# A change to a kernel

A Trainium2 kernel in raw Bass. Each change is traced through the code before it is run; then its result is given, and at the end why.

## The inputs

From the reference program:

~~~python
kernel_name = 'mk_gnn_preln_d1_gnn_r8_3109e3'
_drawn_inputs = setup_inputs
def setup_inputs(seed: int=0):
    np.random.seed(seed)
    _w = jnp.asarray
    def _rec_inputs():
        import jax
        import jax.numpy as jnp
        _gk = jax.random.key(seed)
        x = -0.0003713 + 1 * jax.random.normal(jax.random.fold_in(_gk, 1), (6250, 256), jnp.float32)
        _s = jax.random.randint(jax.random.fold_in(_gk, 2), (100000,), 0, 6250, jnp.int32)
        _d = jax.random.randint(jax.random.fold_in(_gk, 3), (100000,), 0, 6250, jnp.int32)
        _loop = jnp.arange(6250, dtype=jnp.int32)
        src = jnp.concatenate([_s, _d, _loop])
        dst = jnp.concatenate([_d, _s, _loop])
        _o = jnp.argsort(dst, stable=True)
        src = src[_o]
        dst = dst[_o]
        edge_attr_65 = 0.000166551 + 1.00014 * jax.random.normal(jax.random.fold_in(_gk, 11), (206250, 65), jnp.float32)
        return (x, src, dst, edge_attr_65)
    x, src, dst, edge_attr_65 = _rec_inputs()
    def _L0_gnn_setup():
        import jax, jax.numpy as jnp
        import numpy as np
        N_NODES = 6250
        N_EDGES = 100000
        D = 256
        F_EDGE = 64
        LN_EPS = 1e-05
        key = jax.random.key(seed)
        ks = jax.random.split(key, 12)
        s = 0.05
        return {'x': jax.random.normal(ks[0], (N_NODES, D), jnp.float32), 'edge_index': jax.random.randint(ks[1], (2, N_EDGES), 0, N_NODES, jnp.int64), 'edge_attr': jax.random.normal(ks[2], (N_EDGES, F_EDGE + 1), jnp.float32), 'W_e1': jax.random.normal(ks[3], (D, F_EDGE), jnp.float32) * s, 'b_e1': jnp.zeros((D,), jnp.float32), 'W_e2': jax.random.normal(ks[4], (D, D), jnp.float32) * s, 'b_e2': jnp.zeros((D,), jnp.float32), 'W_le': jax.random.normal(ks[5], (D, D), jnp.float32) * s, 'b_le': jnp.zeros((D,), jnp.float32), 'W_g1': jax.random.normal(ks[6], (D, D), jnp.float32) * s, 'b_g1': jnp.zeros((D,), jnp.float32), 'ln_g': jnp.ones((D,), jnp.float32), 'ln_b': jnp.zeros((D,), jnp.float32), 'W_g2': jax.random.normal(ks[7], (D, D), jnp.float32) * s, 'b_g2': jnp.zeros((D,), jnp.float32)}
    _L0_gnn_all = _L0_gnn_setup()
    _L0_gnn_in = {k: v for k, v in _L0_gnn_all.items() if k in ('W_e1', 'b_e1', 'W_e2', 'b_e2', 'W_le', 'b_le', 'W_g1', 'b_g1', 'ln_g', 'ln_b', 'W_g2', 'b_g2')}
    del _L0_gnn_all
    return {'x': x, 'src': src, 'dst': dst, 'edge_attr_65': edge_attr_65, 'L0_gnn_W_e1': _L0_gnn_in['W_e1'], 'L0_gnn_b_e1': _L0_gnn_in['b_e1'], 'L0_gnn_W_e2': _L0_gnn_in['W_e2'], 'L0_gnn_b_e2': _L0_gnn_in['b_e2'], 'L0_gnn_W_le': _L0_gnn_in['W_le'], 'L0_gnn_b_le': _L0_gnn_in['b_le'], 'L0_gnn_W_g1': _L0_gnn_in['W_g1'], 'L0_gnn_b_g1': _L0_gnn_in['b_g1'], 'L0_gnn_ln_g': _L0_gnn_in['ln_g'], 'L0_gnn_ln_b': _L0_gnn_in['ln_b'], 'L0_gnn_W_g2': _L0_gnn_in['W_g2'], 'L0_gnn_b_g2': _L0_gnn_in['b_g2']}
def setup_inputs(seed=0):
    import zlib
    import numpy as np
    out = dict(_drawn_inputs(seed))
    spreads = {'L0_gnn_b_e1': (0.0, 2.0),
     'L0_gnn_b_e2': (0.0, 0.445),
     'L0_gnn_b_le': (0.0, 0.1),
     'L0_gnn_b_g1': (0.0, 2.0),
     'L0_gnn_ln_g': (1.0, 0.2),
     'L0_gnn_ln_b': (0.0, 0.1),
     'L0_gnn_b_g2': (0.0, 0.1)}
    factors = {'edge_attr_65': 4.079, 'L0_gnn_W_e1': 4.893}
    for name, (base, spread) in spreads.items():
        noise = np.random.default_rng([zlib.crc32(name.encode()), seed]).standard_normal(out[name].shape)
        drawn = base * np.exp(spread * noise) if base else spread * noise
        out[name] = jnp.asarray(drawn.astype(out[name].dtype))
    for name, factor in factors.items():
        out[name] = (out[name] * factor).astype(out[name].dtype)
    return out
~~~

## The kernel

This version passes the check below. Parts that the changes do not touch are left out, as marked.

~~~python
import concourse.bass as bass
from concourse import mybir
from contextlib import ExitStack
F32 = mybir.dt.float32
F32R = mybir.dt.float32r
I32 = mybir.dt.int32
ALU = mybir.AluOpType
ACT = mybir.ActivationFunctionType
AX = mybir.AxisListType
N = 6250
E = 206250
D = 256
F = 64
EPS = 1e-05
P = 128
NT = 49
NP = NT * P
LAST = N - (NT - 1) * P
ST = 125
NS = E // ST
TILES = (E + P - 1) // P
FULL = E // P
TAIL = E - FULL * P
UNITS = TILES // 4
GU = 7
GROUPS = (UNITS + GU - 1) // GU
GE = GU * 4 * P
TOP = NP - P
NR = 3
NX = 4
NW = 1
NM = 4
FUSE = 7
SPLIT = 9
EDGES = 1
LATE = 8
FIRST = 8
ASIDE = 4
COUNT = 12
OWN = 9
HOLD = 2
NXT = 3
TILE_AFTER = {g: 6 * ((g - 3) // GU) + (g - 3) % GU for g in range(3, GROUPS) if (g - 3) % GU < GU - 1}
NEED = 8
NODE_GROUPS = [(4 * g, min(4, NT - 4 * g)) for g in range((NT + 3) // 4)]
def gnn(nc, x, src, dst, src_m, dst_m, pol_m, pol, first, attrT, W_e1T, b_e1, b_e1r, W_e2, b_e2, W_leT, b_le,
        W_g1T, b_g1, ln_g, ln_b, W_g2T, b_g2, out):
    ctx = ExitStack()
    with ctx:
        tables = nc.dram_tensor("gather_table", [NP, D], F32, kind="Internal").ap()
        aggd = nc.dram_tensor("aggregate_table", [NP + P, D], F32, kind="Internal").ap()
        def sb(name, shape, dt=F32, c=ctx):
            return c.enter_context(nc.sbuf_tensor(name, shape, dt))
        def sem(name, c=ctx):
            return c.enter_context(nc.semaphore(name))
        bank = [ctx.enter_context(nc.psum_tensor(f"bank{i}", [P, 512], F32)) for i in range(8)]
# ... lines 57 to 127 left out
            def weights(eng):
                for dst_ap, src_ap in loads:
                    eng.dma_start(dst_ap, src_ap).then_inc(s_w, 16)
            def indices(eng):
                eng.wait_ge(s_z, 3)
                for dst_ap, src_ap in edges:
                    eng.dma_start(dst_ap, src_ap).then_inc(s_i, 16)
# ... lines 135 to 149 left out
            def fuse(eng):
                eng.wait_ge(s_w, 16 * len(loads))
                for k in range(2):
                    for m in range(2):
                        eng.matmul(bank[0][:, D * k:D * k + D], we2[:, m, P * k:P * k + P], wle[:, m, :],
                                   start=(m == 0), stop=(m == 1))
                for m in range(2):
                    last = eng.matmul(bank[1][:, 0:D], be2[:, m:m + 1].broadcast_to([P, P]), wle[:, m, :],
                                      start=(m == 0), stop=(m == 1))
                last.then_inc(s_c, 1)
            def count_bad(eng):
                eng.wait_ge(s_bad, 1)
                eng.wait_ge(s_m, 6)
                eng.matmul(bank[6][0:1, D:D + 1], bad[:, 0:1], ones[:, 0:1], start=True, stop=True).then_inc(s_f, 1)
            n = [0]
            def link(eng, ins):
                n[0] += 1
                ins.then_inc(s_v, 1)
                eng.wait_ge(s_v, n[0])
# ... lines 169 to 210 left out
                link(eng, eng.tensor_scalar(gt[:, :], gt[:, :], 0.01, None, ALU.add))
                yield
            def aside(eng):
                eng.memset(low2[:, :], 0.0)
                eng.tensor_copy(need[:, 3:GROUPS], need_i[:, :, :].rearrange("p a b -> p (a b)")[:, 0:GROUPS - 3])
                yield
                link(eng, eng.tensor_copy(g1r[0:1, :], bg1[:, :]))
                eng.tensor_tensor(g1r[32:33, :], bg1[:, :], g1r[0:1, :].bitcast(F32), ALU.subtract)
                yield
                link(eng, eng.tensor_copy(g2r[0:1, :], bg2[:, :]))
                eng.tensor_tensor(g2r[32:33, :], bg2[:, :], g2r[0:1, :].bitcast(F32), ALU.subtract).then_inc(s_gb, 1)
                yield
                eng.tensor_reduce(low2[:, 0:1], slot[:, 0:FULL], axis=AX.X, op=ALU.max)
                yield
                link(eng, eng.tensor_tensor(need[:, 3:GROUPS], base[:, 3:GROUPS], need[:, 3:GROUPS], ALU.subtract))
                eng.tensor_reduce(low2[:, 4:5], need[:, 3:GROUPS], axis=AX.X, op=ALU.min)
                yield
                eng.tensor_reduce(low2[:, 1:2], slot[:, 0:FULL], axis=AX.X, op=ALU.min)
                yield
                eng.tensor_copy(low2[0:TAIL, 2:3], slot[0:TAIL, FULL:TILES])
                link(eng, eng.tensor_copy(low2[0:TAIL, 3:4], slot[0:TAIL, FULL:TILES]))
                yield
                link(eng, eng.tensor_scalar(low2[:, 0:4:2], low2[:, 0:4:2], 0.0, None, ALU.is_gt))
                eng.tensor_scalar(low2[:, 4:5], low2[:, 4:5], 0.0, None, ALU.is_lt)
                link(eng, eng.tensor_scalar(low2[:, 1:4:2], low2[:, 1:4:2], float(1 - P), None, ALU.is_lt))
                eng.tensor_reduce(bad[:, 0:1], low2[:, :], axis=AX.X, op=ALU.max).then_inc(s_bad, 1)
                yield
            def flag(eng):
                eng.wait_ge(s_f, 1)
                eng.tensor_copy(flag_i[:, :], bank[6][0:1, D:D + 1]).then_inc(s_fl, 1)
            return {"weights": weights, "indices": indices, "gpsimd": gpsimd, "fuse": fuse, "count_bad": count_bad,
                    "vector": vector, "edges": slots_and_gates, "aside": aside, "flag": flag, "s_i": s_i, "n_i": 16 * len(edges), "s_w": s_w,
                    "n_w": 16 * len(loads)}
        s_x = [sem(f"s_x{i}") for i in range(len(NODE_GROUPS))]
        def nodes(c, tag, s_o1, s_o, again, cx):
            h = sb(f"h{tag}", [P, 2, 4, D], F32, c)
            nb = sb(f"nb{tag}", [P, NT], F32, c)
            x_sb = sb(f"x_sb{tag}", [P, NT, D], F32, cx)
            G = len(NODE_GROUPS)
            s_z = sem(f"s_z{tag}", c)
            s_bl = sem(f"s_bl{tag}", c)
            s_st = sem(f"s_st{tag}", c)
            s_ag = sem(f"s_ag{tag}", c)
            s_sq = sem(f"s_sq{tag}", c)
            s_rs = sem(f"s_rs{tag}", c)
            s_n = sem(f"s_n{tag}", c)
            s_h = sem(f"s_h{tag}", c)
            s_hb = sem(f"s_hb{tag}", c)
            s_t = sem(f"s_t{tag}", c)
            s_e = sem(f"s_e{tag}", c)
            s_id = sem(f"s_id{tag}", c)
            def loads(eng):
                for g, (t, n) in enumerate(NODE_GROUPS[:-1]):
                    eng.dma_start(x_sb[:, t:t + n, :],
                                  x[t * P:(t + n) * P, :].rearrange("(t p) d -> p t d", p=P)).then_inc(s_x[g], 16)
                    if g == 0:
                        eng.dma_start(ble[:, :], b_le[None, :].broadcast_to([P, D])).then_inc(s_bl, 16)
                eng.wait_ge(s_z, 1)
                eng.dma_start(x_sb[0:LAST, NT - 1, :], x[(NT - 1) * P:N, :]).then_inc(s_x[-1], 16)
            def stores(eng):
                for g, (t, n) in enumerate(NODE_GROUPS):
                    eng.wait_ge(s_hb, g + 1)
                    eng.dma_start(tables[t * P:(t + n) * P, :].rearrange("(t p) d -> p t d", p=P),
                                  x_sb[:, t:t + n, :]).then_inc(s_o1 if g < FIRST else s_o, 16)
                    yield g
            def vector(eng):
                eng.memset(x_sb[96:P, NT - 1, :], 0.0).then_inc(s_z, 1)
                def finish_group(g):
                    t, n = NODE_GROUPS[g]
                    eng.wait_ge(s_sq, g + 1)
                    eng.reciprocal(rs[:, t:t + n], rs[:, t:t + n]).then_inc(s_rs, 1)
                    eng.wait_ge(s_rs, g + 1)
                    eng.scalar_tensor_tensor(out=nb[:, t:t + n], in0=mv[:, t:t + n, 0], scalar=-1.0,
                                             in1=rs[:, t:t + n], op0=ALU.mult, op1=ALU.mult).then_inc(s_n, 1)
                for s in range(G + 1):
                    if s < G:
                        t, n = NODE_GROUPS[s]
                        eng.wait_ge(s_x[s], 16 * (again + 1))
                        for k in range(t, t + n):
                            last = eng.bn_stats(st[:, k, :], x_sb[:, k, :])
                        last.then_inc(s_st, 1)
                        eng.wait_ge(s_st, s + 1)
                        for k in range(t, t + n):
                            last = eng.bn_aggr(mv[:, k, :], st[:, k, :])
                        last.then_inc(s_ag, 1)
                    if s == 0:
                        finish_group(0)
                    if s >= 2:
                        finish_group(s - 1)
                    yield s
            def scalar(eng):
                def evacuate(g):
                    t, n = NODE_GROUPS[g]
                    eng.wait_ge(s_t, g + 1)
                    for k in range(2):
                        last = eng.copy(aggT[:, k, t * P:(t + n) * P], bank[4 + 2 * (g % 2) + k][:, 0:n * P])
                    last.then_inc(s_e, 1)
                eng.wait_ge(s_id, 3)
                def root(g):
                    t, n = NODE_GROUPS[g]
                    eng.wait_ge(s_ag, g + 1)
                    eng.activation(rs[:, t:t + n], mv[:, t:t + n, 1], ACT.Sqrt, bias=eps[:, 0:1]).then_inc(s_sq, 1)
                root(0)
                for g, (t, n) in enumerate(NODE_GROUPS):
                    if 2 <= g + 1 < G:
                        root(g + 1)
                    eng.wait_ge(s_n, g + 1)
                    if g >= 2:
                        eng.wait_ge(s_hb, g - 1)
                        eng.wait_ge(s_t, g - 1)
                    for j in range(n):
                        last = eng.activation(h[:, g % 2, j, :], x_sb[:, t + j, :], ACT.Relu,
                                              bias=nb[:, t + j:t + j + 1], scale=rs[:, t + j:t + j + 1])
                    last.then_inc(s_h, 1)
                    if g == 0:
                        root(1)
                    if 1 <= g < G - HOLD:
                        evacuate(g - 1)
                    yield g
                for g in range(G - HOLD - 1, G):
                    evacuate(g)
            def gpsimd(eng):
                eng.memset(eps[:, :], EPS).then_inc(s_id, 1)
                eng.memset(ident[:, :], 0.0).then_inc(s_id, 1)
                eng.wait_ge(s_id, 2)
                eng.affine_select(out=ident[:, :], in_=ident[:, :], compare_op=ALU.not_equal, fill=1.0,
                                  base=0, pattern=[[-1, P]], channel_multiplier=1).then_inc(s_id, 1)
                eng.wait_ge(s_bl, 16)
                for g, (t, n) in enumerate(NODE_GROUPS):
                    eng.wait_ge(s_h, g + 1)
                    for j in range(n):
                        last = eng.tensor_tensor(x_sb[:, t + j, :], h[:, g % 2, j, :], ble[:, :], ALU.add)
                    last.then_inc(s_hb, 1)
                    yield g
            def tensor(eng):
                eng.wait_ge(s_id, 3)
                for g, (t, n) in enumerate(NODE_GROUPS):
                    eng.wait_ge(s_h, g + 1)
                    if g >= 2:
                        eng.wait_ge(s_e, g - 1)
                    for j in range(n):
                        for k in range(2):
                            last = eng.transpose(bank[4 + 2 * (g % 2) + k][:, j * P:j * P + P],
                                                 h[:, g % 2, j, k * P:k * P + P], ident[:, :])
                    last.then_inc(s_t, 1)
                    yield g
            return {"loads": loads, "stores": stores, "vector": vector, "scalar": scalar, "gpsimd": gpsimd,
                    "tensor": tensor, "h": h, "s_e": s_e, "s_hb": s_hb, "s_id": s_id}
        s_oa = sem("s_oa")
        s_o1 = sem("s_o1")
        s_wg = sem("s_wg")
        s_wt = sem("s_wt")
        s_sl = sem("s_sl")
        s_gb = sem("s_gb")
        s_fl = sem("s_fl")
        r_load = [sem(f"r_load{i}") for i in range(NR)]
        r_one = sem("r_one")
        r_rh = sem("r_rh")
        r_rl = sem("r_rl")
        r_l1 = sem("r_l1")
        n_o = sem("n_o")
        early = ExitStack()
        raw = sb("raw", [P, NR, 1024], F32, early)
        rhi = sb("rhi", [P, NM, 512], F32R, early)
        rlo = sb("rlo", [P, NM, 512], F32R, early)
        def part(u):
            return raw[:, (u // 2) % NR, 512 * (u % 2):512 * (u % 2) + 512]
        def loaded(eng, u):
            eng.wait_ge(r_load[(u // 2) % NR], 32 * ((u // 2) // NR + 1))
        def load_raw(eng, n):
            w = min(1024, E - 1024 * n)
            for r in (0, F):
                eng.dma_start(raw[r:r + F, n % NR, 0:w], attrT[1:1 + F, 1024 * n:1024 * n + w]).then_inc(r_load[n % NR], 16)
        def raw_high(eng, u):
            loaded(eng, u)
            if u >= NM:
                eng.wait_ge(r_l1, 2 * (u - NM) + 2)
            eng.copy(rhi[:, u % NM, :], part(u)).then_inc(r_rh, 1)
        def raw_low(eng, u):
            loaded(eng, u)
            eng.wait_ge(r_rh, u + 1)
            eng.tensor_tensor(rlo[F:P, u % NM, :], part(u)[F:P], rhi[F:P, u % NM, :].bitcast(F32),
                              ALU.subtract).then_inc(r_rl, 1)
        def nodes_again():
            with ExitStack() as c:
                s_ob = sem("s_ob", c)
                b = nodes(c, "b", s_ob, s_ob, 1, c)
                block = c.enter_context(nc.Block())
                @block.sync
                def _(eng):
                    b["loads"](eng)
                    for _ in b["stores"](eng):
                        pass
                    eng.wait_ge(s_ob, 16 * len(NODE_GROUPS))
                @block.scalar
                def _(eng):
                    for _ in b["scalar"](eng):
                        pass
                @block.gpsimd
                def _(eng):
                    for _ in b["gpsimd"](eng):
                        pass
                @block.tensor
                def _(eng):
                    for _ in b["tensor"](eng):
                        pass
                @block.vector
                def _(eng):
                    for _ in b["vector"](eng):
                        pass
        def edge_path():
            with ExitStack() as c:
                a = setup(c)
                mhl = sb("mhl", [P, 2, 4, 2, D], F32R, c)
                mh = mhl[:, :, :, 0, :]
                ml = mhl[:, :, :, 1, :]
                with ExitStack() as cx:
                    b = nodes(c, "a", s_o1, s_oa, 0, cx)
                hh = sb("hh", [P, 2, 2, 512], F32R, c)
                hl = sb("hl", [P, 2, 2, 512], F32R, c)
                oh = sb("oh", [P, 3, 4, P], F32R, c)
                xt = sb("xt", [P, NXT, D], F32, c)
                sb("apart", [P, D], F32, c)
                agw = sb("agw", [P, 2, D], F32, c)
                hn = sb("hn", [P, 2, D], F32, c)
                rt = sb("rt", [P, 2, 2, P], F32, c)
                hx = sb("hx", [P, NX, 4, D], F32, c)
                away = b["h"][:, 1, :, :].rearrange("p (a b) (c d) -> p a (b c) d", a=2, c=2)
                r_hx = [sem(f"r_hx{i}", c) for i in range(4 * NX)]
                r_hh = sem("r_hh", c)
                r_hl = sem("r_hl", c)
                r_l2 = sem("r_l2", c)
                r_sd = sem("r_sd", c)
                r_t = sem("r_t", c)
                r_mh = sem("r_mh", c)
                r_ml = sem("r_ml", c)
                r_oh = sem("r_oh", c)
                r_aw = sem("r_aw", c)
                r_sg = sem("r_sg", c)
                r_ev = sem("r_ev", c)
                n_x = [sem(f"n_x{i}", c) for i in range(NXT)]
                n_up = sem("n_up", c)
                n_st = sem("n_st", c)
                n_ag = sem("n_ag", c)
                n_sq = sem("n_sq", c)
                n_rs = sem("n_rs", c)
                n_hn = sem("n_hn", c)
                n_tu = sem("n_tu", c)
                n_rt = sem("n_rt", c)
                n_dn = sem("n_dn", c)
                n_y = sem("n_y", c)
                r_tr = sem("r_tr", c)
                r_ad = sem("r_ad", c)
                LA = [bank[0], bank[1]]
                LB = [bank[2], bank[3], bank[4], bank[5]]
                SG = [bank[6], bank[7]]
                def after(t):
                    return min(GU * (t // 6) + t % 6 + 3, GROUPS - 1)
                def home(t):
                    return LA[0] if t == NT - 1 else SG[after(t) % 2]
                def rows(t):
                    return LAST if t == NT - 1 else P
                def seeds(u):
                    return u - 1 + u // 2
                block = c.enter_context(nc.Block())
                @block.sync
                def _(eng):
                    def x_load(t):
                        if t >= NXT:
                            eng.wait_ge(n_o, 16 * (t - NXT + 1))
                        eng.dma_start(xt[0:rows(t), t % NXT, :], x[t * P:t * P + rows(t), :]).then_inc(n_x[t % NXT], 16)
                    def store(t):
                        eng.wait_ge(n_y, t + 1)
                        eng.dma_start(out[t * P:t * P + rows(t), :], xt[0:rows(t), t % NXT, :]).then_inc(n_o, 16)
                    b["loads"](eng)
                    a["weights"](eng)
                    load_raw(eng, 0)
                    for g in b["stores"](eng):
                        if g == EDGES:
                            a["indices"](eng)
                        if g == LATE:
                            load_raw(eng, 1)
                    load_raw(eng, 2)
                    eng.dma_start(wg1[:, :, :], W_g1T.rearrange("(k p) n -> p k n", p=P)).then_inc(s_wg, 16)
                    eng.dma_start(wg2[:, :, :], W_g2T.rearrange("(k p) n -> p k n", p=P)).then_inc(s_wg, 16)
                    eng.wait_ge(s_o1, 16 * FIRST)
                    for t in range(NXT):
                        x_load(t)
                    place = {(GU * g + 23) // 2: t for g, t in TILE_AFTER.items()}
                    done = 0
                    for n in range(NR, (UNITS + 1) // 2):
                        eng.wait_ge(r_rl, 2 * (n - NR) + 2)
                        load_raw(eng, n)
                        if n in place:
                            done = place[n] + 1
                            if done >= 2:
                                x_load(done + 1)
                            store(done - 1)
                    for t in range(done, NT):
                        if t >= 1 and t + 2 < NT:
                            x_load(t + 2)
                        store(t)
                @block.gpsimd
                def _(eng):
                    a["gpsimd"](eng)
                    for _ in b["gpsimd"](eng):
                        pass
                    eng.wait_ge(a["s_i"], a["n_i"])
                    eng.wait_ge(s_o1, 16 * FIRST)
                    eng.wait_ge(s_oa, 16 * (len(NODE_GROUPS) - FIRST))
                    for u in range(UNITS):
                        if u >= NX and u % NW == 0:
                            eng.wait_ge(r_t, 2 * (u + NW - 1 - NX) + 2)
                        for j in range(4):
                            t = 4 * u + j
                            eng.indirect_dma_start(out=hx[:, u % NX, j, :], out_offset=None, in_=tables,
                                                   in_offset=bass.IndirectOffsetOnAxis(ap=sidx[:, t:t + 1], axis=0)
                                                   ).then_inc(r_hx[t % (4 * NX)], 16)
                @block.scalar
                def _(eng):
                    def hidden_high(u):
                        if u >= 2:
                            eng.wait_ge(r_l2, 2 * (u - 2) + 2)
                        for k in range(2):
                            eng.wait_ge(r_l1, 2 * u + k + 1)
                            eng.activation(hh[:, u % 2, k, :], LA[k][:, :], ACT.Relu).then_inc(r_hh, 1)
                    def seed(u):
                        eng.wait_ge(r_ml, 2 * (u - 2) + 2)
                        for q in range(u % 2, 2):
                            eng.copy(LB[(2 * u + q) % 4][:, :].rearrange("p (j n) -> p j n", j=2),
                                     c2[:, :].rearrange("p (a n) -> p a n", a=1).broadcast_to([P, 2, D])).then_inc(r_sd, 1)
                    def message_high(u, q):
                        if u >= 2:
                            eng.wait_ge(r_sg, u - 1)
                        eng.wait_ge(r_t, 2 * u + q + 1)
                        eng.activation(mh[:, u % 2, 2 * q:2 * q + 2, :],
                                       LB[(2 * u + q) % 4][:, :].rearrange("p (j n) -> p j n", j=2),
                                       ACT.Relu).then_inc(r_mh, 1)
                    def onehot(u):
                        if u >= 2:
                            eng.wait_ge(r_oh, u - 1)
                        for j in range(4):
                            t = 4 * u + j
                            last = eng.activation(away[:, u % 2, j, :], iota[:, :], ACT.Abs, bias=slot[:, t:t + 1])
                        last.then_inc(r_aw, 1)
                    def onehot_end(u):
                        eng.wait_ge(r_aw, u + 1)
                        if u >= 3:
                            eng.wait_ge(r_sg, u - 2)
                        eng.activation(oh[:, u % 3, :, :], away[:, u % 2, :, :], ACT.Relu, bias=1.0,
                                       scale=-1.0).then_inc(r_oh, 1)
                    def window_out(g):
                        eng.wait_ge(r_sg, min(GU * g + GU, UNITS))
                        if g >= 2:
                            eng.wait_ge(r_tr, g - 1)
                        eng.copy(agw[:, g % 2, :], SG[g % 2][:, 0:D]).then_inc(r_ev, 1)
                    def root(t):
                        eng.wait_ge(n_ag, t + 1)
                        eng.activation(rs[:, t:t + 1], mv[:, t:t + 1, 1], ACT.Sqrt, bias=eps[:, 0:1]).then_inc(n_sq, 1)
                    def lift(t):
                        eng.wait_ge(n_tu, t + 1)
                        if t == 0:
                            eng.wait_ge(a["s_w"], a["n_w"])
                        if t >= 2:
                            eng.wait_ge(n_dn, t - 1)
                        for k in range(2):
                            last = eng.activation(rt[:, t % 2, k, :], home(t)[:, D + k * P:D + k * P + P], ACT.Relu,
                                                  bias=lnb[:, k:k + 1], scale=lng[:, k:k + 1])
                        last.then_inc(n_rt, 1)
                    eng.wait_ge(b["s_id"], 1)
                    eng.activation(rs[:, NT - 1:NT], eps[:, :], ACT.Sqrt)
                    for g in b["scalar"](eng):
                        if g == SPLIT:
                            for u in range(2):
                                raw_high(eng, u)
                    eng.wait_ge(s_o1, 16 * FIRST)
                    hidden_high(0)
                    eng.wait_ge(s_sl, 1)
                    eng.wait_ge(b["s_hb"], len(NODE_GROUPS) - 1)
                    onehot(0)
                    onehot_end(0)
                    raw_high(eng, 2)
                    eng.wait_ge(s_wt, 2)
                    for u in range(UNITS):
                        if u + 1 < UNITS:
                            hidden_high(u + 1)
                        t = TILE_AFTER.get(u // GU - 1)
                        if u % GU == 6 and t is not None:
                            lift(t)
                        if u >= 1:
                            onehot_end(u)
                        if u + 3 < UNITS:
                            raw_high(eng, u + 3)
                        if u + 1 < UNITS:
                            onehot(u + 1)
                            if u >= 1:
                                seed(u + 1)
                        message_high(u, 0)
                        message_high(u, 1)
# ... lines 610 to 622 left out
                    def hidden_low(u):
                        if u >= 2:
                            eng.wait_ge(r_l2, 2 * (u - 2) + 2)
                        for k in range(2):
                            eng.wait_ge(r_hh, 2 * u + k + 1)
                            eng.scalar_tensor_tensor(out=hl[:, u % 2, k, :], in0=LA[k][:, :], scalar=0.0,
                                                     in1=hh[:, u % 2, k, :].bitcast(F32),
                                                     op0=ALU.max, op1=ALU.subtract).then_inc(r_hl, 1)
                    def total(u, q):
                        eng.wait_ge(r_l2, 2 * u + q + 1)
                        for j in range(2):
                            t = 4 * u + 2 * q + j
                            eng.wait_ge(r_hx[t % (4 * NX)], 16 * (t // (4 * NX) + 1))
                            b = LB[(2 * u + q) % 4][:, D * j:D * j + D]
                            last = eng.scalar_tensor_tensor(out=b, in0=b, scalar=gt[:, t:t + 1],
                                                            in1=hx[:, u % NX, 2 * q + j, :],
                                                            op0=ALU.mult, op1=ALU.add)
                        last.then_inc(r_t, 1)
                    def message_low(u):
                        if u >= 2:
                            eng.wait_ge(r_sg, u - 1)
                        for q in range(2):
                            eng.wait_ge(r_mh, 2 * u + q + 1)
                            eng.scalar_tensor_tensor(out=ml[:, u % 2, 2 * q:2 * q + 2, :],
                                                     in0=LB[(2 * u + q) % 4][:, :].rearrange("p (j n) -> p j n", j=2),
                                                     scalar=0.0,
                                                     in1=mh[:, u % 2, 2 * q:2 * q + 2, :].bitcast(F32),
                                                     op0=ALU.max, op1=ALU.subtract).then_inc(r_ml, 1)
                    def window_add(g):
                        b0 = eng.value_load(base_i[0:1, g:g + 1], min_val=0, max_val=TOP)
                        eng.wait_ge(r_tr, g + 1)
                        if g == 0:
                            eng.wait_ge(b["s_e"], len(NODE_GROUPS))
                        if g >= 1:
                            eng.wait_ge(r_ad, g)
                        to = aggT[:, :, bass.ds(b0, P)]
                        eng.tensor_tensor(to, to, SG[g % 2][:, D:D + 2 * P].rearrange("p (k n) -> p k n", k=2),
                                          ALU.add).then_inc(r_ad, 1)
                    def stats(t):
                        eng.wait_ge(n_up, t + 1)
                        eng.bn_stats(st[:, t, :], home(t)[:, 0:D]).then_inc(n_st, 1)
                    def moments(t):
                        eng.wait_ge(n_st, t + 1)
                        eng.bn_aggr(mv[:, t, :], st[:, t, :]).then_inc(n_ag, 1)
                    def invert(t):
                        eng.wait_ge(n_sq, t + 1)
                        eng.reciprocal(rs[:, t:t + 1], rs[:, t:t + 1]).then_inc(n_rs, 1)
                    def norm(t):
                        eng.wait_ge(n_rs, t + 1)
                        if t >= 2:
                            eng.wait_ge(n_tu, t - 1)
                        eng.tensor_scalar(hn[:, t % 2, :], home(t)[:, 0:D], mv[:, t, 0:1], rs[:, t:t + 1],
                                          ALU.subtract, ALU.mult).then_inc(n_hn, 1)
                    def finish(t):
                        eng.wait_ge(n_dn, t + 1)
                        eng.wait_ge(n_x[t % NXT], 16 * (t // NXT + 1))
                        r = rows(t)
                        eng.tensor_tensor(xt[0:r, t % NXT, :], home(t)[0:r, 0:D], xt[0:r, t % NXT, :],
                                          ALU.add).then_inc(n_y, 1)
# ... lines 682 to 740 left out
                    def first_layer(u):
                        eng.wait_ge(r_rl, u + 1)
                        if u == 0:
                            eng.wait_ge(r_one, 1)
                            eng.wait_ge(s_wt, 1)
                        for k in range(2):
                            if u >= 1:
                                eng.wait_ge(r_hl, 2 * (u - 1) + k + 1)
                            eng.matmul(LA[k][:, :], w1r[:, 0, k * P:k * P + P], rhi[:, u % NM, :], start=True, stop=False)
                            eng.matmul(LA[k][:, :], w1r[:, 1, k * P:k * P + P], rlo[:, u % NM, :],
                                       start=False, stop=True).then_inc(r_l1, 1)
# ... lines 752 to 793 left out
                    def window_turn(g):
                        eng.wait_ge(r_ev, g + 1)
                        for k in range(2):
                            last = eng.transpose(SG[g % 2][:, D + k * P:D + k * P + P], agw[:, g % 2, k * P:k * P + P], ident[:, :])
                        last.then_inc(r_tr, 1)
                    def up(t, k):
                        if k == 0:
                            if t == 0:
                                eng.wait_ge(s_wg, 32)
                                eng.wait_ge(s_gb, 1)
                            eng.wait_ge(r_ad, after(t) + 1)
                            eng.matmul(home(t)[:, 0:D], onr[:, :], g1r[:, :], start=True, stop=False)
                        last = eng.matmul(home(t)[:, 0:D], aggT[:, k, t * P:t * P + P], wg1[:, k, :], start=False, stop=(k == 1))
                        if k == 1:
                            last.then_inc(n_up, 1)
                    def turn(t):
                        eng.wait_ge(n_hn, t + 1)
                        for k in range(2):
                            last = eng.transpose(home(t)[:, D + k * P:D + k * P + P], hn[:, t % 2, k * P:k * P + P], ident[:, :])
                        last.then_inc(n_tu, 1)
                    def down(t, k):
                        if k == 0:
                            eng.wait_ge(n_rt, t + 1)
                            eng.matmul(home(t)[:, 0:D], onr[:, :], g2r[:, :], start=True, stop=False)
                        last = eng.matmul(home(t)[:, 0:D], rt[:, t % 2, k, :], wg2[:, k, :], start=False, stop=(k == 1))
                        if k == 1:
                            last.then_inc(n_dn, 1)
# ... lines 821 to 890 left out
                    def _(eng):
                        eng.memset(zz[:, :, :], 0.0).then_inc(s0, 1)
                        eng.wait_ge(s2, 1)
                        eng.tensor_copy(tr[:, :], tr_i[:, :])
                    @block.gpsimd
                    def _(eng):
                        eng.memset(low[:, :], 1.0).then_inc(s1, 1)
                        eng.iota(tr_i[:, :], pattern=[[0, 1]], base=NP, channel_multiplier=1).then_inc(s2, 1)
                        eng.wait_ge(s1, 1)
                        eng.affine_select(out=low[:, :], in_=low[:, :], compare_op=ALU.is_gt, fill=0.0,
                                          base=0, pattern=[[-1, P]], channel_multiplier=1)
                    @block.sync
                    def _(eng):
                        eng.wait_ge(s0, 1)
                        for t in range(0, NT + 1, 2):
                            eng.dma_start(aggd[t * P:(t + 2) * P, :].rearrange("(t p) d -> p t d", p=P),
                                          zz[:, :, :]).then_inc(s3, 16)
                        eng.wait_ge(s3, 16 * len(range(0, NT + 1, 2)))
# ... lines 909 to 920 left out
                    with nc.Block() as block:
                        @block.sync
                        def _(eng):
                            for s in every:
                                eng.sem_clear(s)
                        @block.gpsimd
                        def _(eng):
                            eng.dma_reset(range(sg.num, sg.num + 1))
                            eng.dma_reset(range(s_sc.num, s_sc.num + 1))
                            eng.sem_clear(sg)
                            eng.sem_clear(s_sc)
                    with nc.Block() as block:
                        @block.sync
                        def _(eng):
                            e0 = i * ST
                            eng.dma_start(raw[:, :], attrT[1:1 + F, bass.ds(e0, ST)]).then_inc(sl, 16)
                            eng.dma_start(pl[:, :], pol[bass.ds(e0, ST)][:, None]).then_inc(sl, 16)
                            eng.dma_start(si[:, :], src[bass.ds(e0, ST)][:, None]).then_inc(sl, 16)
                            eng.dma_start(di[:, :], dst[bass.ds(e0, ST)][:, None]).then_inc(sl, 16)
                            eng.dma_start(dbi[:, :], dst[bass.ds(e0, ST)][None, :].broadcast_to([ST, ST])).then_inc(sl, 16)
                        @block.gpsimd
                        def _(eng):
                            eng.wait_ge(sl, 80)
                            eng.indirect_dma_start(out=hx[:, :], out_offset=None, in_=tables,
                                                   in_offset=bass.IndirectOffsetOnAxis(ap=si[:, 0:1], axis=0)).then_inc(sg, 16)
                            eng.wait_ge(s_ss, 1)
                            eng.indirect_dma_start(out=aggd,
                                                   out_offset=bass.IndirectOffsetOnAxis(ap=ti[:, 0:1], axis=0),
                                                   in_=ssum[:, :], in_offset=None, compute_op=ALU.add).then_inc(s_sc, 16)
                            eng.wait_ge(s_sc, 16)
                        @block.tensor
                        def _(eng):
                            eng.wait_ge(sl, 80)
                            for k in range(2):
                                last = eng.matmul(bank[k][:, 0:ST], w1[0:F, k * P:k * P + P], raw[:, :], start=True, stop=True)
                            last.then_inc(s_l1, 1)
                            eng.wait_ge(s_hid, 1)
                            for k in range(2):
                                eng.matmul(bank[2][0:ST, 0:D], hid[:, k, :], wc[:, k, :], start=(k == 0), stop=False)
                            eng.matmul(bank[2][0:ST, 0:D], ones[0:1, 0:ST], c2[0:1, :], start=False, stop=True).then_inc(s_l2, 1)
                            eng.wait_ge(s_ms, 1)
                            eng.matmul(bank[3][0:ST, 0:D], eq[:, :], msr[:, :], start=True, stop=True).then_inc(s_sum, 1)
                        @block.scalar
                        def _(eng):
                            eng.wait_ge(s_l1, 1)
                            for k in range(2):
                                last = eng.activation(hid[:, k, :], bank[k][:, 0:ST], ACT.Relu, bias=b1[:, k:k + 1])
                            last.then_inc(s_hid, 1)
                        @block.vector
                        def _(eng):
                            n = [0]
                            def link(ins):
                                n[0] += 1
                                ins.then_inc(s_v, 1)
                                eng.wait_ge(s_v, n[0])
                            eng.wait_ge(sl, 80)
                            link(eng.tensor_scalar(gate[:, :], pl[:, :], 0.0, 1.0, ALU.max, ALU.min))
                            link(eng.tensor_scalar(gate[:, :], gate[:, :], 0.01, None, ALU.add))
                            link(eng.tensor_copy(df[:, :], di[:, :]))
                            link(eng.tensor_copy(dbf[:, :], dbi[:, :]))
                            link(eng.tensor_scalar(eq[:, :], dbf[:, :], df[:, 0:1], None, ALU.is_equal))
                            link(eng.tensor_tensor(lm[:, :], eq[:, :], low[0:ST, 0:ST], ALU.mult))
                            link(eng.tensor_reduce(cnt[:, :], lm[:, :], axis=AX.X, op=ALU.max))
                            link(eng.tensor_tensor(dl[:, :], tr[0:ST, :], df[:, :], ALU.subtract))
                            link(eng.tensor_tensor(dup[:, :], dl[:, :], cnt[:, :], ALU.mult))
                            link(eng.tensor_tensor(tf[:, :], dup[:, :], df[:, :], ALU.add))
                            link(eng.tensor_copy(ti[:, :], tf[:, :]))
                            eng.wait_ge(s_l2, 1)
                            eng.wait_ge(sg, 16)
                            link(eng.scalar_tensor_tensor(out=msg[:, :], in0=bank[2][0:ST, 0:D], scalar=gate[:, 0:1],
                                                          in1=hx[:, :], op0=ALU.mult, op1=ALU.add))
                            eng.tensor_scalar(msr[:, :], msg[:, :], 0.0, None, ALU.max).then_inc(s_ms, 1)
                            eng.wait_ge(s_sum, 1)
                            eng.tensor_copy(ssum[:, :], bank[3][0:ST, 0:D]).then_inc(s_ss, 1)
                ag = sb(f"ag{tag}", [P, 2, D], F32, c)
                s_al = [sem(f"s_al{tag}{i}", c) for i in range(2)]
                s_at = sem(f"s_at{tag}", c)
                s_ad = sem(f"s_ad{tag}", c)
                with nc.Block() as block:
                    @block.sync
                    def _(eng):
                        for t in range(NT):
                            if t >= 2:
                                eng.wait_ge(s_at, t - 1)
                            eng.dma_start(ag[:, t % 2, :], aggd[t * P:(t + 1) * P, :]).then_inc(s_al[t % 2], 16)
                    @block.tensor
                    def _(eng):
                        for t in range(NT):
                            eng.wait_ge(s_al[t % 2], 16 * (t // 2 + 1))
                            if t >= 2:
                                eng.wait_ge(s_ad, t - 1)
                            for k in range(2):
                                last = eng.transpose(bank[t % 2][:, k * P:k * P + P], ag[:, t % 2, k * P:k * P + P], ident[:, :])
                            last.then_inc(s_at, 1)
                    @block.vector
                    def _(eng):
                        for t in range(NT):
                            eng.wait_ge(s_at, t + 1)
                            to = aggT[:, :, t * P:(t + 1) * P]
                            eng.tensor_tensor(to, bank[t % 2][:, 0:2 * P].rearrange("p (k n) -> p k n", k=2), to,
                                              ALU.add).then_inc(s_ad, 1)
        def node_update():
            with ExitStack() as c:
                xt = sb("u_xt", [P, D], F32, c)
                hn = sb("u_hn", [P, D], F32, c)
                rt = sb("u_rt", [P, 2, P], F32, c)
                u_x = sem("u_x", c)
                u_up = sem("u_up", c)
                u_v = sem("u_v", c)
                u_ag = sem("u_ag", c)
                u_sq = sem("u_sq", c)
                u_hn = sem("u_hn", c)
                u_tu = sem("u_tu", c)
                u_rt = sem("u_rt", c)
                u_dn = sem("u_dn", c)
                u_y = sem("u_y", c)
                u_o = sem("u_o", c)
                block = c.enter_context(nc.Block())
                def rows(t):
                    return LAST if t == NT - 1 else P
                @block.sync
                def _(eng):
                    for t in range(NT):
                        r = rows(t)
                        if t >= 1:
                            eng.wait_ge(u_o, 16 * t)
                        eng.dma_start(xt[0:r, :], x[t * P:t * P + r, :]).then_inc(u_x, 16)
                        eng.wait_ge(u_y, t + 1)
                        eng.dma_start(out[t * P:t * P + r, :], xt[0:r, :]).then_inc(u_o, 16)
                    eng.wait_ge(u_o, 16 * NT)
                @block.tensor
                def _(eng):
                    for t in range(NT):
                        if t >= 1:
                            eng.wait_ge(u_hn, t)
                        eng.matmul(bank[0][:, 0:D], onr[:, :], g1r[:, :], start=True, stop=False)
                        eng.matmul(bank[0][:, 0:D], aggT[:, 0, t * P:t * P + P], wg1[:, 0, :], start=False, stop=False)
                        eng.matmul(bank[0][:, 0:D], aggT[:, 1, t * P:t * P + P], wg1[:, 1, :], start=False,
                                   stop=True).then_inc(u_up, 1)
                        eng.wait_ge(u_hn, t + 1)
                        if t >= 1:
                            eng.wait_ge(u_rt, t)
                        for k in range(2):
                            last = eng.transpose(bank[1][:, k * P:k * P + P], hn[:, k * P:k * P + P], ident[:, :])
                        last.then_inc(u_tu, 1)
                        eng.wait_ge(u_rt, t + 1)
                        if t >= 1:
                            eng.wait_ge(u_y, t)
                        eng.matmul(bank[2][:, 0:D], onr[:, :], g2r[:, :], start=True, stop=False)
                        eng.matmul(bank[2][:, 0:D], rt[:, 0, :], wg2[:, 0, :], start=False, stop=False)
                        eng.matmul(bank[2][:, 0:D], rt[:, 1, :], wg2[:, 1, :], start=False, stop=True).then_inc(u_dn, 1)
                @block.scalar
                def _(eng):
                    for t in range(NT):
                        eng.wait_ge(u_ag, t + 1)
                        eng.activation(rs[:, t:t + 1], mv[:, t:t + 1, 1], ACT.Sqrt, bias=eps[:, 0:1]).then_inc(u_sq, 1)
                        eng.wait_ge(u_tu, t + 1)
                        if t >= 1:
                            eng.wait_ge(u_dn, t)
                        for k in range(2):
                            last = eng.activation(rt[:, k, :], bank[1][:, k * P:k * P + P], ACT.Relu,
                                                  bias=lnb[:, k:k + 1], scale=lng[:, k:k + 1])
                        last.then_inc(u_rt, 1)
                @block.vector
                def _(eng):
                    for t in range(NT):
                        r = rows(t)
                        eng.wait_ge(u_up, t + 1)
                        eng.bn_stats(st[:, t, :], bank[0][:, 0:D]).then_inc(u_v, 1)
                        eng.wait_ge(u_v, 2 * t + 1)
                        eng.bn_aggr(mv[:, t, :], st[:, t, :]).then_inc(u_ag, 1)
                        eng.wait_ge(u_sq, t + 1)
                        eng.reciprocal(rs[:, t:t + 1], rs[:, t:t + 1]).then_inc(u_v, 1)
                        eng.wait_ge(u_v, 2 * t + 2)
                        if t >= 1:
                            eng.wait_ge(u_tu, t)
                        eng.tensor_scalar(hn[:, :], bank[0][:, 0:D], mv[:, t, 0:1], rs[:, t:t + 1],
                                          ALU.subtract, ALU.mult).then_inc(u_hn, 1)
                        eng.wait_ge(u_dn, t + 1)
                        eng.wait_ge(u_x, 16 * (t + 1))
                        eng.tensor_tensor(xt[0:r, :], bank[2][0:r, 0:D], xt[0:r, :], ALU.add).then_inc(u_y, 1)
        def stored():
            with nc.Block() as block:
                @block.sync
                def _(eng):
                    eng.wait_ge(n_o, 16 * NT)
        with early:
            edge_path()
        crowded = nc.values_load(flag_i[0:1, 0:1], min_val=0, max_val=P)
        with nc.If(crowded > 0):
            nodes_again()
            general_path("b")
            node_update()
        stored()
def kernel(**inputs):
    import numpy as _np
    import concourse.bacc as _bacc
    from concourse import mybir as _mybir
    from concourse.bass_utils import run_bass_kernel_spmd as _run
    w = {k: _np.asarray(v) for k, v in inputs.items()}
    p = "L0_gnn_"
    data = [
        ("x", w["x"]), ("src", w["src"]), ("dst", w["dst"]),
        ("src_m", w["src"][:FULL * P].reshape(FULL, P).T), ("dst_m", w["dst"][:FULL * P].reshape(FULL, P).T),
        ("pol_m", w["edge_attr_65"][:FULL * P, 0].reshape(FULL, P).T), ("pol", w["edge_attr_65"][:, 0]),
        ("first", w["dst"][::GE]),
        ("attrT", _np.ascontiguousarray(w["edge_attr_65"].T)),
        ("W_e1T", _np.ascontiguousarray(w[p + "W_e1"].T)), ("b_e1", w[p + "b_e1"].reshape(2, P).T), ("b_e1r", w[p + "b_e1"]),
        ("W_e2", w[p + "W_e2"]), ("b_e2", w[p + "b_e2"].reshape(2, P).T),
        ("W_leT", _np.ascontiguousarray(w[p + "W_le"].T)), ("b_le", w[p + "b_le"]),
        ("W_g1T", _np.ascontiguousarray(w[p + "W_g1"].T)), ("b_g1", w[p + "b_g1"]),
        ("ln_g", w[p + "ln_g"].reshape(2, P).T), ("ln_b", w[p + "ln_b"].reshape(2, P).T),
        ("W_g2T", _np.ascontiguousarray(w[p + "W_g2"].T)), ("b_g2", w[p + "b_g2"]),
    ]
    nc = _bacc.Bacc("TRN2", target_bir_lowering=False, num_devices=1)
    arrays, args = {}, []
    for name, a in data:
        a = _np.ascontiguousarray(a)
        arrays[f"in_{name}"] = a
        args.append(nc.dram_tensor(f"in_{name}", a.shape, _mybir.dt.from_np(a.dtype), kind="ExternalInput").ap())
    o = nc.dram_tensor("out_0", (N, D), _mybir.dt.float32, kind="ExternalOutput").ap()
    gnn(nc, *args, o)
    r = _run(nc, [arrays], core_ids=[0])
    return r.results[0]["out_0"]
~~~

## The check

Each version is built for the chip and then run in the instruction-level simulator with its race detector on. The run must end, and the outputs must be finite and agree with the reference within bounds. A version can fail by a data race, a semaphore race, a deadlock, NaN or inf, wrong values, a read of memory that it has not written, or a refusal by the build. The simulator fills memory that was never written with NaN and refuses most reads of bytes that still belong to an earlier tile. The race detector takes semaphore waits and drains, with what follows from them, as order. Queue order serves between TensorE's matmuls and transposes, except in the row-tile case below; on another engine it does not order a compute instruction's write after an earlier compute instruction's read, whatever the distance. It also counts as data races, when nothing orders them, two engines on one PSUM bank and 32-partition quadrant, reads included; two matmuls from different row tiles of one tiling mode into one bank and quadrant; and two Pool instructions in which different Q7 cores both read or both write the same 16 partitions, the cores being counted from each operand's start partition. A wait on an engine's compute instruction covers its earlier compute instructions. Most reads of SBUF or PSUM bytes last written under another tensor's name are refused, padding included.

## Change 1, to the kernel above

~~~diff
--- before.py
+++ after.py
@@ -1108,10 +1108,10 @@
             edge_path()
         crowded = nc.values_load(flag_i[0:1, 0:1], min_val=0, max_val=P)
         with nc.If(crowded > 0):
+            stored()
             nodes_again()
             general_path("b")
             node_update()
-        stored()
 def kernel(**inputs):
     import numpy as _np
     import concourse.bacc as _bacc
~~~

### Trace

1. The diff has one file part with two edits. The added line puts `stored()` first inside `with nc.If(crowded > 0):`, before `nodes_again()`. The removed line took `stored()` from after the If, where it ran on both outcomes. `stored()` is a Block whose only instruction is `eng.wait_ge(n_o, 16 * NT)` on sync, threshold 784. It touches semaphore `n_o`, and through it the DRAM tensor `out` and the SBUF tile `xt` as the stores' source.

2. Who increments `n_o`? Only `store(t)`: `eng.wait_ge(n_y, t + 1)`, then the DMA from `xt[0:rows(t), t % NXT, :]` with `.then_inc(n_o, 16)`. Constants: TILES = 1612, UNITS = 403, GROUPS = 58, NT = 49. `place` maps `(7 * g + 23) // 2` to t, and the loop over n runs 3 to 201. The first entry is g = 3: n = 22, t = 0. The last in range is g = 54: n = 200, t = 44, so `done` = 45. g = 55 gives 204, out of range. The tail loop stores t = 45 to 48. In all 49 stores run, total 784, so the moved wait can be met whenever it is reached.

3. Which stores are waited on inside `edge_path`? `x_load(t)` waits `16 * (t - NXT + 1)`. For t = 3 that is 16, covering store 0. For t = 24 it is 352, stores 0 to 21. The last is `x_load(48)`, issued at tail t = 46 before `store(46)`: 16 * 46 = 736. At that point exactly stores 0 to 45 are issued, so 736 means all of them landed. Stores 46, 47 and 48 have no later wait in `edge_path`; their only printed wait is the one in `stored()`.

4. Which outcome does the data give? One group holds GE = 7 * 4 * 128 = 3584 edges sorted by `dst`. A node has 206250 / 6250 = 33 edges on average, so a window spans about 109 nodes, under 128. The summed degree deviates by about 60 edges, near two nodes, so overflowing 128 is remote. Parts of `slots_and_gates` are left out, but the printed aside flags slots above 0 or below 1 - P. `flag_i` should read 0 and the If is skipped.

5. Skipped If: does anything touch the bytes of stores 46 to 48? They read `xt` slots 46 % 3 = 1, 2 and 0, which are distinct. Each slot was filled by `finish(t)` and handed over by `n_y`. After `edge_path` the tile `xt` is out of scope, but `nodes_again`, `general_path` and `node_update` allocate and write only on the taken branch. `values_load` reads `flag_i`, another tensor. So no later access overlaps those slots, and rows 5888 to 6249 of `out` are written once. No pair of accesses is left unordered by the missing wait.

6. Is there an unordered wait or clear on `n_o`? The printed `sem_clear` and `dma_reset` calls sit in the general path, inside the If. On the skipped path no printed instruction waits on or clears `n_o` after `edge_path`. The three increments therefore arrive with nobody to confuse.

7. Does the program end before the three stores land? Nothing printed after the If holds for them. The DMA page says the semaphore's full count is the proof of landing, and a fixed latency near 2 µs precedes it. So on a chip the end relies on whatever follows the kernel; the Trainium skill does not say that an end waits for queued DMAs. The stores are already issued, though, and the values they carry are final: `n_y` reached 47, 48 and 49 before their issue. Their data needs no further instruction of any engine. An event-driven run that processes outstanding DMAs delivers these rows; one that stops with the engines would leave 362 rows as NaN.

8. Taken branch, briefly: `stored()` comes first and waits for 784, reachable by step 2. All stores then land before `nodes_again` reuses SBUF and before `node_update` writes `out`. That orders the two writes of `out` more strongly than the old place did. No cycle appears, since `store` depends only on `n_y` from the finished edge block.

9. Weighing: no new operand, buffer or shape exists, and no hang can follow. The one exposed point is the completion of stores 46 to 48 at the program's end. No later access conflicts with them, and they need nothing but their own queues, so the forecast is a pass. The riskiest access is `store(48)`, closed for its data by `eng.wait_ge(n_y, t + 1)`. The remaining doubt is an end that drops or objects to DMAs in flight.

Verdict before the run: it passes the check (chance of passing: 69 in 100).

### Result

The version failed with a semaphore race.

~~~text
SemaphoreRace: The program ends on core 0 but no engine of the core is ordered after these semaphore increments. Wait for each on core 0 before the program ends (a plain Pool drain also waits for Pool's own DMAs):
  semaphore $127 n_o: SP (I-907) (incremented it to 752), SP (I-909) (incremented it to 768), SP (I-911) (incremented it to 784)
~~~

## Trying a fix

Steps 3 and 7 found this: `n_o` at 752, 768 and 784 is stores 46, 47 and 48, unwaited when the If is skipped. The removed trailing `stored()` is the fault. A repair must supply the 784 wait on both outcomes; after the If does, keeping the early one.

~~~diff
--- before.py
+++ after.py
@@ -1113,4 +1113,5 @@
             general_path("b")
             node_update()
+        stored()
 def kernel(**inputs):
     import numpy as _np
~~~

With the If skipped, sync again waits for 784 before the end, so all three increments are ordered. All 49 stores are issued, so the wait can be met. On the taken branch the early wait stays and the late one repeats a count already reached. The remaining risk is a clear of `n_o` in left-out lines or a refusal of a second Block, both unlikely, as the first kernel already waited there. Chance of passing: 96 in 100.

The patched version passed the check.

The run confirms that a wait for 784 after the If removes the semaphore race when the If is skipped; the patched version was not run on a chip. The patch cures the fault and keeps the early `stored()` before `nodes_again()`. It gives up only the removal of the last call. When the If is taken, the second wait repeats a count already reached, and this run does not show that branch at work.

## Why change 1 failed

The rule that decides the case comes from the message: each DMA's semaphore increment must be ordered before the program ends, whether or not anything touches the data again. Before the change the `stored()` after the If supplied that order on both branches, beyond the 736 that `x_load(48)` waits for.

On a chip, the Trainium skill's page "DMA: Bandwidth & Descriptors" gives the full semaphore count as the proof that the data has landed. Harm to the last rows of `out` is possible but unsettled, and not run.

The trace in hindsight. Step 7 went wrong. Step 3 had isolated the three stores, "their only printed wait is the one in `stored()`", and step 7 found that "Nothing printed after the If holds for them". It then asked only whether the rows would be delivered, and took final data as enough. The increments themselves were not weighed as an obligation. Step 6 looked at `n_o` only for later waits and clears, and closed because none existed; the absence of a wait was the fault. Step 9 forecast a pass, although it named an end that "objects to DMAs in flight" as a doubt.

The printed code gave the hint: `stored()` is a whole Block with one wait and no consumer after it, called where both branches reach it. `node_update` likewise ends its sync stream with `eng.wait_ge(u_o, 16 * NT)`.

The order that step 8 describes exists only on the taken branch, and the patched version keeps it there. The deciding counts in steps 2 and 3 hold.

To carry over. When a change moves a final semaphore wait into a conditional, compute the last count waited for on the skipped branch; under this checker any DMA's increment above it that no engine is ordered after is a semaphore race at the program's end, even if nothing reads the data again.
